# A change to a kernel

A Trainium2 kernel in raw Bass. Each change is traced through the code before it is run; then its result is given, and at the end why.

## The inputs

From the reference program:

~~~python
kernel_name = 'mk_adaln_ffn_d2_seqx_r4_01d0be'
~~~

The reference program's inputs, by name, type and shape:

~~~text
x: float32 [16, 256, 256]
cond_1024: float32 [16, 256]
L0_cond_W: float32 [256, 512]
L0_cond_b: float32 [256]
L0_cond_alpha: float32 [256]
L0_ffn_gate_w: float32 [256, 8]
L0_ffn_gate_b: float32 [8]
L0_ffn_w1: float32 [8, 256, 1024]
L0_ffn_b1: float32 [8, 1024]
L0_ffn_w2: float32 [8, 1024, 256]
L0_ffn_b2: float32 [8, 256]
L1_cond_router_w: float32 [8, 256]
L1_cond_router_t_w: float32 [8, 256]
L1_cond_router_bias: float32 [8]
L1_cond_sw1: float32 [512, 256]
L1_cond_sw3: float32 [512, 256]
L1_cond_sw2: float32 [256, 512]
L1_cond_rw1: float32 [8, 128, 256]
L1_cond_rw2: float32 [8, 256, 128]
L1_ffn_w1: float32 [1024, 256]
L1_ffn_b1: float32 [1024]
L1_ffn_w2: float32 [256, 1024]
L1_ffn_b2: float32 [256]
~~~

## The kernel

This version passes the check below. Parts that the changes do not touch are left out, as marked.

~~~python
from contextlib import ExitStack
import concourse.bass as bass
from concourse import mybir
P = 128
BATCH, STEPS, D = 16, 256, 256
N = BATCH * STEPS
TILES = N // P
STEPS_PER_TILE = P // BATCH
DC = D // P
E = 8
F = 1024
FC = F // P
HS = 512
HSC = HS // P
GT = 4
GROUPS = TILES // GT
GN = GT * P
RING = 4
ADDED = GROUPS // 2
# ... lines 20 to 49 left out
AX = mybir.AxisListType
F32 = mybir.dt.float32
F16 = mybir.dt.float16
# ... lines 53 to 55 left out
U8 = mybir.dt.uint8
# ... lines 57 to 59 left out
STEP_GROUPS = (range(0, 2), range(2, 4), range(4, 8))
STEPS_M = len(STEP_GROUPS)
HALF_STEP = 2 * GT
# ... lines 63 to 66 left out
ROW_BUFS = 4
# ... lines 68 to 71 left out
DEFERRED = 4
def unit_order():
    order = []
    outputs = lambda g: [(g, 2 * HSC + q) for q in range(GT)]
# ... lines 76 to 81 left out
    for n in range(0, len(tail), 2):
        order += tail[n:n + 2] + rest[n:n + 2]
    return order + rest[len(tail):]
ORDER = unit_order()
UNIT = dict(enumerate(ORDER))
TAIL_UNIT = ORDER.index((GROUPS - 1, 2))
LAST_PART = ORDER.index((GROUPS - 1, 2 * HSC - 1)) + 1
def output_unit(g, q):
    return ORDER.index((g, 2 * HSC + q))
# ... lines 91 to 96 stand in the diff
C_SLOT_TILE = 0
C_BASE = C_SLOT_TILE + SLOT_TILES
C_FLOOR = C_BASE + E
# ... lines 100 to 102 left out
C_TOKEN = C_LANE + 1
# ... lines 104 to 106 left out
def build_program(nc, zT, xn, h0T, WT, b_row, alphaT, gate_wT, gate_b, w1T, b1T, w2T, b2, rwT, rtwT, rbias,
                  sw1T, sw3T, sw2T, rw1T, rw2T, fw1n, fb1T, fw2n, fb2, const, pads_d, rows_d, results_d, mrows_d, mresults_d, rweights_d, out):
    ctx = ExitStack()
    with ctx:
        def sb(name, shape, dt):
            return ctx.enter_context(nc.sbuf_tensor(name, shape, dt))
        def sem(name):
            return ctx.enter_context(nc.semaphore(name))
        ps = ctx.enter_context(nc.psum_tensor("ps", [P, 8, 512], F32))
# ... lines 116 to 123 left out
        def carve(a):
            at = [0]
            def part(n, dt=F32):
                size = n if dt == F32 else n // 2
                piece = a[:, at[0]:at[0] + size]
                at[0] += size
                assert at[0] <= a.shape[-1], at
                return piece if dt == F32 else piece.bitcast(dt)
            return part
        part = carve(area)
        x1 = part(TILES * D).rearrange("p (j d) -> p j d", d=D)
        y = part(TILES * D).rearrange("p (j d) -> p j d", d=D)
# ... lines 136 to 148 stand in the diff
        rs2 = vs[:, 1, 0:D]
        diag = vs[:, 2, 0:DC * P].rearrange("p (c n) -> p c n", c=DC)
        part_ = carve(y[:, TILES - GT:].rearrange("p q d -> p (q d)"))
# ... lines 152 to 154 left out
        bq2 = part(D)
        r_m1, r_k1, r_half = (part(STEP_TILES).rearrange("p (t a) -> p t a", a=1) for n in range(3))
        r_gate, slot_m = (part(2 * STEP_TILES).rearrange("p (k t a) -> p k t a", k=2, a=1) for n in range(2))
        work = sb("work", [P, 9216], F32)
        part = carve(work[:])
# ... lines 160 to 169 left out
        part = carve(work[:])
# ... lines 171 to 184 left out
        zero_rows = work[:, zero_at:zero_at + ROW].rearrange("p (q n) -> p q n", q=SQ)
        hrow = work[:, hrow_at:].bitcast(F16).rearrange("p (t n) -> p t n", t=HELD * RING)
        hrow_out = work[:, hrow_at:].rearrange("p (t n) -> p t n", t=HELD * RING)
# ... lines 188 to 190 left out
        part = carve(lane[:])
        xT = part(2 * 2 * DC * ST, F16).rearrange("p (b s k n) -> p b s k n", b=2, s=2, k=DC)
# ... lines 193 to 200 stand in the diff
        obuf_flat = part(2 * SQ * D)
        obuf = obuf_flat.rearrange("p (b q d) -> p b q d", b=2, q=SQ)
        stage_flat = stage[:].rearrange("p b n -> p (b n)")
        part = carve(stage_flat)
        mw_words = part(ROW_BUFS * 512).rearrange("p (b n) -> p b n", b=ROW_BUFS)
        mrow = xsn_flat[:, 0:ROW_BUFS * SQ * MROW].rearrange("p (b q n) -> p b q n", b=ROW_BUFS, q=SQ)
        part = carve(obuf_flat)
        mxT = part(2 * 2 * DC * ST, F16).rearrange("p (b s k n) -> p b s k n", b=2, s=2, k=DC)
        wq_words = wq_flat.bitcast(F32)
        part = carve(wq_words[:, 1024:])
        mw = mw_words.bitcast(F16)
# ... lines 212 to 214 left out
        hid_words = hid.rearrange("p s f n -> p (s f n)").bitcast(F32)
        part = carve(hid_words)
        mout = part(TILE_BUFS * SQ * D).rearrange("p (b q d) -> p b q d", b=TILE_BUFS, q=SQ)
# ... lines 218 to 223 stand in the diff
        h0 = sb("h0", [P, DC, BATCH], F32)
        alpha = sb("alpha", [P, DC], F32)
# ... lines 226 to 250 left out
        place = sb("place", [P, LATE, 1], F32)
# ... lines 252 to 257 left out
        inv = sb("inv", [P, 2], F32)
        sw = sb("sw", [P, FC + DC], F32)
        swr = sb("swr", [P, FC + DC], F32)
# ... lines 261 to 266 stand in the diff
        hmax = sb("hmax", [P, FC], F32)
        rtw = sb("rtw", [P, DC, E], F32)
        rw = sb("rw", [P, DC, E], F32)
        rw_s = sb("rw_s", [P, 2, DC, E], F16)
# ... lines 271 to 289 left out
        identb = sb("identb", [P, P], BF16)
# ... lines 291 to 333 left out
        bq2_in = sem("bq2_in")
# ... lines 335 to 348 left out
        out_done = sem("out_done")
# ... lines 350 to 386 left out
        bq_ready = sem("bq_ready")
# ... lines 388 to 393 left out
        wt_cp = sem("wt_cp")
        yq_m = sem("yq_m")
        yq_n = sem("yq_n")
        yq_p = sem("yq_p")
        inv_ready = sem("inv_ready")
        mx_ps = sem("mx_ps")
        x_out = sem("x_out")
        xb_ready = sem("xb_ready")
        last_out = sem("last_out")
# ... lines 403 to 408 stand in the diff
        hb_qd = sem("hb_qd")
        ob_ps = sem("ob_ps")
        ob_s = sem("ob_s")
        ob = sem("ob")
        count = {"v": 0}
        def link(dve, ins):
            count["v"] += 1
            ins.then_inc(vchain, 1)
            dve.wait_ge(vchain, count["v"])
        CH = 1024 // STEPS_PER_TILE
        def w_chunk(i, s, part):
            c, n = s // STEPS_PER_TILE, s % STEPS_PER_TILE
            at = 1024 * (c % 2) + CH * n
# ... lines 422 to 426 left out
        def route_op(dve, b, n):
            wide = [P, RING, E]
# ... lines 429 to 440 left out
            elif n in (1, 7):
                dve.tensor_reduce(m1[:], sel[:], AX.X, ALU.max).then_inc(route_step, 1)
            elif n in (2, 8):
                dve.tensor_tensor(t8[:, 0], sel[:], m1[:].broadcast_to(wide), ALU.is_equal).then_inc(route_step, 1)
            elif n in (3, 9):
                dve.tensor_tensor(t8[:, 0], t8[:, 0], pr, ALU.mult).then_inc(route_step, 1)
            elif n in (4, 10):
                dve.tensor_reduce(k1[:], t8[:, 0], AX.X, ALU.max).then_inc(route_step, 1)
# ... lines 449 to 464 left out
            elif n == 15:
                dve.tensor_reduce(slot[:], t8[:], AX.X, ALU.add).then_inc(route_step, 1)
            elif n == 16:
                dve.tensor_tensor(base[:], RANKS[:, RING * E:], base[:], ALU.add).then_inc(route_step, 1)
            else:
                if b >= HELD:
                    dve.wait_ge(row_out[b % HELD], 2 * RING * 16 * (b // HELD))
                at = RING * (b % HELD)
# ... lines 473 to 485 left out
        def early_table_op(dve, n, t, base):
# ... lines 487 to 494 left out
            elif n == 1:
                dve.tensor_scalar(full[:], full[:], MAGIC, MAGIC, ALU.add, ALU.subtract).then_inc(step, 1)
# ... lines 497 to 502 left out
            elif n == 5:
                dve.tensor_reduce(now[:, 0], past[:, 0:K, 0:E], AX.X, ALU.add).then_inc(step, 1)
            elif n == 6:
                dve.tensor_tensor(past[:, 0:K, 0:E], past[:, 0:K, 0:E], jumps(K, E), ALU.mult).then_inc(step, 1)
            elif n == 7:
                dve.tensor_reduce(now[:, 1], past[:, 0:K, 0:E], AX.X, ALU.add).then_inc(step, 1)
# ... lines 509 to 515 left out
        def late_table_op(dve, n, t):
            step, ready, experts, rooms = t
            now = tile_f[:, :, EARLY:]
            whole, half = place[:, 0:LATE_WHOLE], place[:, LATE_WHOLE:]
# ... lines 520 to 554 left out
            elif n == 15:
                ins = dve.tensor_tensor(jump[:], seg_at[:, 1:], seg_at[:, 0:SEGS], ALU.subtract)
# ... lines 557 to 560 left out
            elif n == 18:
                ins = dve.scalar_tensor_tensor(whole, number(LATE_WHOLE), pairs[:, 0:1], number(LATE_WHOLE), ALU.min, ALU.add)
            elif n == 19:
                ins = dve.tensor_scalar(half, number(HALF_TILES), pairs[:, 1:2], None, ALU.add)
            elif n == 20:
                ins = dve.tensor_tensor(*past_ends(LATE, seg_ends[:], place[:]), ALU.is_le)
            elif n == 21:
                ins = dve.tensor_reduce(now[:, 0], past[:], AX.X, ALU.add)
            elif n == 22:
                ins = dve.scalar_tensor_tensor(now[:, 0], past[:, :, E - 1:E], -float(E), now[:, 0], ALU.mult, ALU.add)
            elif n == 23:
                ins = dve.tensor_tensor(past[:], past[:], jumps(LATE, SEGS), ALU.mult)
            elif n == 24:
                ins = dve.tensor_reduce(now[:, 1], past[:], AX.X, ALU.add)
            elif n == 25:
                ins = dve.scalar_tensor_tensor(now[:, 1], now[:, 1], seg_at[:, 0:1], place[:], ALU.add, ALU.add)
# ... lines 577 to 583 left out
        def is_tile(n, k):
            return isinstance(n, int) and n == k
# ... lines 586 to 589 left out
        def stored_by(n):
            return 16 * sum(blocks_of(k) for k in range(n % 2, n + 1, 2))
        def psh(b):
            return ps[:, b].bitcast(F16)
        def unit_bank(v):
            return 4 + v % 4 if v < TILES_FROM else 5 + v % 3
# ... lines 596 to 603 stand in the diff
            pe.wait_ge(mw_used, 11)
            for k in range(DC):
                for c in range(FC):
                    last = pe.transpose(psb(3 + k)[:, c * P:(c + 1) * P],
                                        wq_n[:, 0, c * D + k * P:c * D + (k + 1) * P], identb[:])
# ... lines 609 to 641 left out
        def hid_of(g):
            if g <= DEFERRED:
                return hid1
            at = 2 * (g - DEFERRED - 1)
# ... lines 646 to 650 left out
        def mixture_pe(pe):
# ... lines 652 to 657 left out
            def transposes(g):
                rows_ = xrow[g // 4][:, g % 4].bitcast(F16)
                for s in range(2):
                    if g:
                        pe.wait_ge(xs_T, 2 * g - 1 + s)
                    for h in range(2):
                        pe.wait_ge(xn_lo if s else xn_hi, 2 * g + h + 1)
                        for k in range(DC):
                            for q in range(2 * h, 2 * h + 2):
                                last = pe.transpose(psh(s)[:, k * GN + q * P:k * GN + (q + 1) * P],
                                                    rows_[:, q, s * D + k * P:s * D + (k + 1) * P], identh[:])
                    last.then_inc(in_T, 1)
            def router(g):
# ... lines 671 to 674 left out
                for q in range(GT):
                    at = (GT * (g - STEP_GROUPS[m][0]) + q) * E
# ... lines 677 to 716 left out
            def units(a, b):
# ... lines 718 to 743 left out
            def tile_transposes(n):
# ... lines 745 to 747 left out
                rows_, wide = mrow[:, n % ROW_BUFS].bitcast(F16), P * blocks_of(n)
# ... lines 749 to 786 left out
        def mixture_act(act):
            def input_hi(g):
                for i in (2 * g, 2 * g + 1):
                    h = slice(2 * (i % 2), 2 * (i % 2) + 2)
                    act.wait_ge(x_in[i % 4], 16 * (i // 4) + 16)
                    act.activation(xrow[g // 4][:, g % 4, h].bitcast(F16)[:, :, 0:D], x1[:, 2 * i:2 * i + 2], ACT.Copy,
                                   scale=A_SCALE).then_inc(xn_hi, 1)
# ... lines 794 to 887 left out
        def mix_route_op(dve, m, n):
# ... lines 889 to 969 left out
            else:
                at = first_tile(m)
                ins = dve.tensor_copy(mslot_of[:, :, at:at + T].rearrange("p k (j a) -> p k j a", a=1), slot_m[:, :, 0:T])
            ins.then_inc(router_step, 1)
        def mixture_dve(dve):
# ... lines 975 to 1013 left out
            def units(a, b):
# ... lines 1015 to 1068 left out
            def tile_lo(n):
                wide = P * blocks_of(n)
                dve.wait_ge(mhi, n + 1)
                dve.scalar_tensor_tensor(mhid[:, n % 2, 1, 0:wide], mv[:, n % 2, 0:wide], V_SCALE, mhid[:, n % 2, 0, 0:wide],
                                         ALU.mult, ALU.subtract).then_inc(mlo, 1)
            def tile_out(n):
# ... lines 1075 to 1079 left out
                dve.tensor_tensor(mout[:, b, 0:q], ps[:, 3 + n % 2, 0:q * D].rearrange("p (q d) -> p q d", q=q),
                                  mgate[:, n % GATE_BUFS, 0:q].broadcast_to([P, q, D]), ALU.mult).then_inc(mout_set, 1)
# ... lines 1082 to 1091 left out
            def combine(g):
# ... lines 1093 to 1096 left out
                dve.tensor_tensor_reduce(yg, yg, routed[b][:, :, 1], scale=1.0, scalar=-FAR, op0=ALU.add, op1=ALU.max,
                                         accum_out=ymax[:, g:g + 1]).then_inc(combined, 1)
            tile_out(SLOT_TILES - 1)
            for v in range(TAIL_UNIT, UNITS * GROUPS):
                shared(v)
                if UNIT[v] == (GROUPS - 1, 5):
                    combine(0)
                if v == LAST_PART:
# ... lines 1105 to 1220 stand in the diff
            link(dve, dve.tensor_scalar(b, b, MAGIC, MAGIC, ALU.add, ALU.subtract))
            return dve.tensor_tensor(b, b, scale, ALU.mult)
# ... lines 1223 to 1246 stand in the diff
            link(dve, dve.tensor_tensor(hmax[:], hmax[:], fb1[:], ALU.add))
            dve.tensor_reduce(pmax[:, 1:2], hmax[:], AX.X, ALU.max).then_inc(mx_in, 1)
            dve.wait_ge(mx_ps, 2)
            link(dve, dve.tensor_reduce(gmax[:, 1:2], ps[:, 7, 0:P], AX.X, ALU.max))
# ... lines 1251 to 1301 stand in the diff
                pool.wait_ge(router_step, MIX_OPS * (step_of(g) + 1))
                pool.wait_ge(xn_lo, 2 * g + 2)
                pool.wait_ge(tok_set, 1 + g // 4)
                for k in range(2):
                    for q in range(GT):
                        at = GT * g + q
                        pool.indirect_dma_start(out=rows_flat, in_=xrow[g // 4][:, g % 4, q], in_offset=None,
                                                out_offset=bass.IndirectOffsetOnAxis(ap=mslot_of[:, k, at:at + 1], axis=0))\
                            .then_inc(moved[g // 2], 16)
            for n in range(SLOT_TILES):
# ... lines 1312 to 1314 left out
                for q in range(blocks_of(n)):
                    pool.indirect_dma_start(out=mresults_d, in_=mout[:, b, q], in_offset=None,
                                            out_offset=bass.IndirectOffsetOnAxis(ap=mdest[:, n % GATE_BUFS, q], axis=0))\
                        .then_inc(mstored[b], 16)
        def ffn_pool(pool):
            pool.wait_ge(lo1, HSC * GROUPS)
# ... lines 1321 to 1334 stand in the diff
                tile(n, n // 2, n % 2)
            with eng.Fori(0, LOOPED // 2) as i:
# ... lines 1337 to 1352 left out
        def experts_pe(pe):
            pe.wait_ge(w_lo, STEPS)
            pe.wait_ge(table_ready, 1)
            def tile(n, m, p):
# ... lines 1357 to 1360 left out
                wide, xrows = P * blocks_of(n), rows_T(n, p)
# ... lines 1362 to 1384 left out
        def experts_act(act):
            def tile(n, m, p):
                for f in range(FC):
# ... lines 1388 to 1392 left out
                    wide = P * blocks_of(n)
                    act.activation(v4[:, f % 4, 0:wide], ps[:, f % 4, 0:wide], ACT.Relu, bias=b1_now[:, p, f:f + 1],
                                   scale=A_SCALE / W_SCALE).then_inc(l1_v, 1)
            slot_tiles(act, tile)
        def all_rows_out(eng, batches):
            for b in range(batches - HELD, batches):
                eng.wait_ge(row_out[b % HELD], 2 * RING * 16 * (b // HELD + 1))
        def split_piece(dve, c):
# ... lines 1401 to 1405 left out
            src = stage[:, c % 2]
            if c < 3:
                hi, lo = (shw[:, s, 1024 * c:1024 * (c + 1)] for s in range(2))
            elif c < 5:
                hi, lo = (rws[:, :, D * s + P * (c - 3):D * s + P * (c - 2)] for s in range(2))
                src = src.rearrange("p (e h) -> p e h", e=E)
            else:
                hi, lo = (rws[:, 4 * (c - 5):4 * (c - 4), 2 * D + D * s:3 * D + D * s] for s in range(2))
                src = src.rearrange("p (e d) -> p e d", d=D)
            link(dve, dve.tensor_scalar(hi, src, W_SCALE, None, ALU.mult))
            dve.scalar_tensor_tensor(lo, src, W_SCALE, hi, ALU.mult, ALU.subtract).then_inc(mw_used, 1)
# ... lines 1417 to 1438 left out
        def experts_dve(dve):
# ... lines 1440 to 1449 left out
            def tile(n, m, p):
                if not is_tile(n, 0):
                    results(n - 1, m - 1 + p, 1 - p)
                for f in range(FC):
# ... lines 1454 to 1456 left out
                    wide = P * blocks_of(n)
# ... lines 1458 to 1481 left out
                if isinstance(n, int):
                    at = n - FIRST_JOB
# ... lines 1484 to 1496 left out
        def rows_to_scatter(pool, b):
            pool.wait_ge(route_step, ROUTE_OPS * (b + 1))
            pool.wait_ge(row_cp, 2 * RING * (b + 1))
            half = slice(RING * (b % HELD), RING * (b % HELD) + RING)
            if b >= HELD:
                pool.wait_ge(row_out[b % HELD], 2 * RING * 16 * (b // HELD))
            at = C_TOKEN + RING * b
# ... lines 1504 to 1576 left out
        block = ctx.enter_context(nc.Block())
        @block.sync
        def _(sp):
            def load_w(i, j):
                src = (w1T, w2T)[j // 2][bass.ds(i, 1)].rearrange("a p n -> p (a n)")
# ... lines 1582 to 1628 left out
            def bias(e, p):
# ... lines 1630 to 1646 left out
            def tile(n, m, p):
# ... lines 1648 to 1652 left out
                first, last = is_tile(n, 0), is_tile(n, SLOT_TILES - 1)
# ... lines 1654 to 1656 left out
                if more:
                    ahead = room(n + 2)
# ... lines 1659 to 1666 left out
                if isinstance(n, int) and FIRST_JOB <= n < JOBS:
                    at = n - FIRST_JOB
# ... lines 1669 to 1674 left out
            sp.dma_start(bq2, fb2.broadcast_to([P, D])).then_inc(bq2_in, 16)
            def load_x1(i):
                half = slice(2 * i, 2 * i + 2)
# ... lines 1678 to 1687 left out
            for g in range(ADDED):
                sp.dma_start(out[:, GT * g:GT * g + GT], x1[:, GT * g:GT * g + GT]).then_inc(x_out, 16)
            def pad_rows_out():
                rows_flat = mrows_d.rearrange("r s n -> (r s) n")
                sp.wait_ge(ends_ready, 1)
                for e in range(E):
                    end = sp.value_load(mends[0:1, e:e + 1], min_val=0, max_val=ROOMS * ST - ST)
                    sp.dma_start(rows_flat[bass.ds(end, ST)], pads_d[e]).then_inc(padded, 16)
            def load_rows_of(n):
# ... lines 1697 to 1710 left out
                src = mrows_d.rearrange("r (q p) n -> (r q) p n", q=SQ)[bass.ds(r, blocks)]
                if by_dma(n):
                    sp.dma_start(mtail[:, b // 2, 0:blocks], src[:, :, D:].rearrange("q p n -> p q n"))\
                      .then_inc(mtail_in[b // 2], 16)
                    sp.dma_start_transpose(mixT(n)[1].rearrange("p s k n -> p (s k) n"),
                                           src.rearrange("q p n -> (q p) n")[:, 0:D].bitcast(F16)).then_inc(mrow_in[b], 16)
                else:
                    sp.dma_start(mrow[:, b, 0:blocks], src.rearrange("q p n -> p q n")).then_inc(mrow_in[b], 16)
            def load_weights_of(n):
# ... lines 1720 to 1723 left out
                sp.dma_start(mw_words[:, b], rweights_d[bass.ds(e, 1)].rearrange("a p n -> p (a n)")).then_inc(mw_ready[b], 16)
# ... lines 1725 to 1739 left out
            for g in range(GROUPS):
                b = g % ROUTED_BUFS
                if g >= ROUTED_BUFS:
                    sp.wait_ge(combined, g - ROUTED_BUFS + 1)
# ... lines 1744 to 1752 stand in the diff
            pool.memset(b_mat, 0.0).then_inc(const0, 1)
            pool.memset(hring[:, 1], 0.0).then_inc(const0, 1)
# ... lines 1755 to 1763 left out
            pool.tensor_copy(identb[:], ident[:]).then_inc(idents, 1)
# ... lines 1765 to 1780 left out
        def _(act):
# ... lines 1782 to 1786 left out
            def weight_hi(i, s):
                if s % STEPS_PER_TILE == 0:
                    act.wait_ge(piece_in[s // STEPS_PER_TILE % 2], 32 * i + 16 * (s // (2 * STEPS_PER_TILE)) + 16)
                act.activation(w_chunk(i, s, 0), w_raw(s), ACT.Copy, scale=W_SCALE).then_inc(w_hi, 1)
            def step(i, s, last_tile=False):
                j, c = s // STEPS_PER_TILE, (s % STEPS_PER_TILE) * BATCH
                act.wait_ge(pre_ready, 32 * i + s + 1)
                act.activation(gate[:, :, :, 1], ps[:, 2 * (j % 2):2 * (j % 2) + 2, c:c + BATCH], ACT.Tanh,
                               scale=0.5 / PRE_SCALE).then_inc(gate_ready, 1)
# ... lines 1796 to 1800 left out
                act.activation(h32, u[:, :, :, 1], ACT.Tanh, scale=0.5).then_inc(h32_ready, 1)
# ... lines 1802 to 1812 left out
            def spread(j):
                act.activation(zs[:, j % 2].rearrange("p s c b v -> p c s b v")[:, :, :, :, 0],
                               z[:, j % RING].rearrange("p c (s b) -> p c s b", b=BATCH), ACT.Copy).then_inc(zs_ready, 1)
# ... lines 1816 to 1829 left out
        def _(dve):
# ... lines 1831 to 1837 left out
            dve.scalar_tensor_tensor(wh_lo, wst[:, 0:2], W_SCALE, wh_hi, ALU.mult, ALU.subtract).then_inc(prep, 1)
# ... lines 1839 to 1845 left out
            dve.tensor_tensor(h_lo, h0[:], h_hi, ALU.subtract).then_inc(lo_ready, 1)
# ... lines 1847 to 1898 left out
        def _(pe):
# ... lines 1900 to 1913 left out
            def logits(half, t):
                at = t % RING * E
# ... lines 1916 to 1920 left out
            def step(i, s, last_tile=False):
                j, c = s // STEPS_PER_TILE, (s % STEPS_PER_TILE) * BATCH
                half, b = j % 2, 2 * (j % 2)
# ... lines 1924 to 1932 left out
                for m in range(DC):
                    for k in range(DC):
                        last = pe.matmul(ps[:, b + m, c:c + BATCH], wh_hi[:, k, m * P:(m + 1) * P],
                                         hring[:, prev, 1, k, pc:pc + BATCH], start=False, stop=(k == DC - 1),
                                         skip_group_check=True)
# ... lines 1938 to 2032 left out
~~~

## The check

Each version is built for the chip and then run in the instruction-level simulator with its race detector on. The run must end, and the outputs must be finite and agree with the reference within bounds. A version can fail by a data race, a semaphore race, a deadlock, NaN or inf, wrong values, a read of memory that it has not written, or a refusal by the build. The simulator fills memory that was never written with NaN and refuses most reads of bytes that still belong to an earlier tile.

## Change 1, to the kernel above

~~~diff
--- before.py
+++ after.py
@@ -91,6 +91,30 @@
 def tile_units(n):
     upto = lambda n: TILES_FROM + min(2 * n, 8 + (TAIL_UNIT - TILES_FROM - 8) * n // SLOT_TILES)
     return range(upto(n), upto(n + 1))
+BY_POSITION = (0, 2, 1, 3, 4, 6, 5, 7)
+POSITION = {g: p for p, g in enumerate(BY_POSITION)}
+BLOCKS = ((0, 2), (1, 3), (4, 6), (5,), (7,))
+HELD_SUMS = (0, None, 1, None, None)
+OUT_BANK = (4, 4, 4, 4, 6)
+ROUND16 = 1024.0
+def sum_units():
+    order = [(0, 0), (0, 1)]
+    for f in range(2, FC):
+        order += [(0, f), (1, f - 2)]
+    order += [(2, 0), (1, FC - 2), (2, 1), (1, FC - 1)]
+    for f in range(2, FC):
+        order += [(2, f), (3, f - 2)]
+    return order + [(3, FC - 2), (3, FC - 1)]
+def is_held(n):
+    return n % 2 == 0
+SUM_UNITS = sum_units()
+TRANSPOSES_AT = {0: 2, 1: 3, 8: 4, 10: 5, 12: 6, 14: 7}
+QUANTISED_HERE = 4
+QUANTISED_AT = {2: 5, 4: 6, 6: 7}
+def held_upto(u):
+    return sum(is_held(n) for n, f in SUM_UNITS[:u])
+def halves_upto(i):
+    return sum(2 * len(b) for b in BLOCKS[:i])
 MIX_SCALE = W_SCALE * A_SCALE
 V_SCALE = 4.0
 OUT_SCALE = W_SCALE * V_SCALE
@@ -136,13 +160,13 @@
         late = part(GROUPS * 2 * DC * GN, F16)
         xs = late.rearrange("p (g s k n) -> p g s k n", g=GROUPS, s=2, k=DC)
         yqT = late[:, 0:DC * N].bitcast(BF16).rearrange("p (k n) -> p k n", k=DC)
-        vq_flat = late[:, DC * N:6 * DC * FC * P].bitcast(U8)
-        vq = vq_flat.rearrange("p (g f n) -> p g f n", g=2, f=FC)
-        y8 = vq_flat.rearrange("p (g n) -> p g n", g=GROUPS)
-        hq1_flat = late[:, 6 * DC * FC * P:]
+        yq16 = late[:, DC * N:].rearrange("p (g n) -> p g n", g=GROUPS)
+        yq = late[:, DC * N:].bitcast(BF16).rearrange("p (g n) -> p g n", g=GROUPS)
+        y_flat = y.rearrange("p j d -> p (j d)")
+        V16 = [y_flat[:, a:a + 4096].bitcast(F16).rearrange("p (f n) -> p f n", f=FC) for a in (0, 4096)]
+        V = [y_flat[:, a:a + 4096].bitcast(BF16).rearrange("p (f n) -> p f n", f=FC) for a in (0, 4096)]
         hid1 = part(2 * HSC * GN, F16).rearrange("p (s c n) -> p s c n", s=2, c=HSC)
         xsn_flat = part(GROUPS // 2 * GT * MROW)
-        yqn = xsn_flat.bitcast(BF16)
         vs_flat = part(3 * GN)
         vs = vs_flat.rearrange("p (b n) -> p b n", b=3)
         h0rep = vs[:, 0, 0:DC * P].rearrange("p (c n) -> p c n", c=DC)
@@ -193,8 +217,6 @@
         w1qT = part(DC * F, BF16).rearrange("p (k f) -> p k f", k=DC)
         w2qT = xT.rearrange("p b s k n -> p (b s k n)").bitcast(BF16).rearrange("p (f d) -> p f d", f=FC)
         hid = part(2 * FC * ST, F16).rearrange("p (s f n) -> p s f n", s=2, f=FC)
-        hq = [a.bitcast(BF16).rearrange("p (f n) -> p f n", f=FC)
-              for a in (hid.rearrange("p s f n -> p (s f n)"), hq1_flat)]
         v_flat = part(4 * ST)
         v4 = v_flat.rearrange("p (b n) -> p b n", b=4)
         v32 = v_flat.rearrange("p (b n) -> p b n", b=2)
@@ -218,6 +240,11 @@
         mhid = part(2 * 2 * ST, F16).rearrange("p (b s n) -> p b s n", b=2, s=2)
         routed = [a.rearrange("p (q k d) -> p q k d", q=GT, k=2)
                   for a in (xsn_flat[:, 0:2 * GT * D], xsn_flat[:, 2 * GT * D:4 * GT * D], stage_flat, wq_words, hid_words)]
+        hid1_words = hid1.rearrange("p s c n -> p (s c n)").bitcast(F32)
+        held_sums = [[work[:, 1024 * f:1024 * (f + 1)] for f in range(FC)],
+                     [a[:, 1024 * n:1024 * (n + 1)] for a, count in ((stage_flat, 2), (hid1_words, 2), (xsn_flat, 4))
+                      for n in range(count)]]
+        late_out = work[:, 0:4 * GT * D].rearrange("p (g q d) -> p g q d", g=GROUPS - ADDED, q=GT)
         xg_tail = sb("xg_tail", [P, 2, SQ, 2], F32)
         xg_dest = xg_tail[:, :, :, 1]
         ones = sb("ones", [P, P], F32)
@@ -261,6 +288,7 @@
         fb1 = sb("fb1", [P, FC], F32)
         sc1 = sb("sc1", [P, FC], F32)
         imax = sb("imax", [P, FC, 4], F32)
+        round16 = sb("round16", [P, 1], F32)
         ymax = sb("ymax", [P, GROUPS], F32)
         pmax = sb("pmax", [P, 2], F32)
         gmax = sb("gmax", [P, 2], F32)
@@ -403,6 +431,7 @@
         yq_ps = sem("yq_ps")
         yq_T = sem("yq_T")
         ia_ps = sem("ia_ps")
+        ia_held = sem("ia_held")
         ia_mx = sem("ia_mx")
         hb_ps = sem("hb_ps")
         hb_h = sem("hb_h")
@@ -596,8 +625,6 @@
         LAST_IN_4 = max(v for v in range(TILES_FROM) if unit_bank(v) == 4)
         def same_bank(v):
             return max((u for u in range(max(v - 4, 0), v) if unit_bank(u) == unit_bank(v)), default=None)
-        def is_last(g):
-            return isinstance(g, int) and g == GROUPS - 1
         def psb(b, n=1):
             return ps[:, b:b + n].rearrange("p b n -> p (b n)").bitcast(BF16)
         def weights_transposed(pe):
@@ -1105,116 +1132,148 @@
                     combine(1)
             for g in range(2, GROUPS):
                 combine(g)
-        def ffn_groups(eng, group):
-            for g in range(GROUPS):
-                group(g, g % 2)
-        def wait_rounded(eng, g, f):
-            eng.wait_ge(hb_qd, FC * g + f + 1)
+        def first_quantised(p):
+            return yq[:, p].rearrange("p (q d) -> p q d", d=D)
+        def banks(u):
+            return ps[:, 2 * (u % 3):2 * (u % 3) + 2].rearrange("p b n -> p (b n)")
+        def ahead(i, f):
+            if HELD_SUMS[i] is not None:
+                return []
+            width, todo = len(BLOCKS[i]), []
+            if i == 1 and f + 2 < FC:
+                todo = [(1, f + 2)]
+            elif i == 3:
+                todo = [(3, f + 4) if f + 4 < FC else (4, f - 4)]
+            elif i == 4 and f + 4 < FC:
+                todo = [(4, f + 4)]
+            return todo
         def ffn_pe(pe):
             pe.wait_ge(first_read, 2 * HSC * GROUPS)
             pe.wait_ge(out_read, GT * GROUPS)
-            def transposes(g):
-                if g < 2:
-                    pe.wait_ge(yq_n, g + 1)
+            def transposes(p):
+                if p < QUANTISED_HERE:
+                    pe.wait_ge(yq_n, p + 1)
                 else:
-                    pe.wait_ge(yq_p, g - 1)
-                    pe.wait_ge(yq_T, g - 1)
+                    pe.wait_ge(yq_p, p - QUANTISED_HERE + 1)
+                if p >= 2:
+                    pe.wait_ge(yq_T, p - 1)
                 for k in range(DC):
                     for q in range(GT):
-                        at = (g % 2) * GT * D + q * D + k * P
-                        last = pe.transpose(psb(5 + g % 2)[:, k * GN + q * P:k * GN + (q + 1) * P], yqn[:, at:at + P],
-                                            identb[:])
+                        last = pe.transpose(psb(6 + p % 2)[:, k * GN + q * P:k * GN + (q + 1) * P],
+                                            first_quantised(p)[:, q, k * P:(k + 1) * P], identb[:])
                 last.then_inc(yq_ps, 1)
-            def row_max(n):
-                pe.wait_ge(yq_T, 2 * n + 1)
-                for f in range(FC):
-                    if FC * n + f >= 2:
-                        pe.wait_ge(ia_mx, FC * n + f - 1)
-                    for m in range(2):
-                        if f == 0 and m == 1:
-                            pe.wait_ge(yq_T, 2 * n + 2)
-                        for k in range(DC):
-                            last = pe.matmul(ps[:, 2 * (f % 2) + m], w1qT[:, k, f * P:(f + 1) * P],
-                                             yqT[:, k, (2 * n + m) * GN:(2 * n + m + 1) * GN],
-                                             start=(k == 0), stop=(k == DC - 1))
-                    last.then_inc(ia_ps, 1)
-                    if f in (2, 5) and 2 * n + 2 + f // 5 < GROUPS:
-                        transposes(2 * n + 2 + f // 5)
+            def sums(u):
+                n, f = SUM_UNITS[u]
+                if u == 2:
+                    pe.wait_ge(wt_cp, 5)
+                if u >= 3:
+                    pe.wait_ge(ia_mx, u - 2)
+                    if is_held(SUM_UNITS[u - 3][0]):
+                        pe.wait_ge(ia_held, held_upto(u - 2))
+                for m in range(2):
+                    if f == 0:
+                        pe.wait_ge(yq_T, 2 * n + m + 1)
+                    for k in range(DC):
+                        last = pe.matmul(ps[:, 2 * (u % 3) + m], w1qT[:, k, f * P:(f + 1) * P],
+                                         yqT[:, k, (2 * n + m) * GN:(2 * n + m + 1) * GN],
+                                         start=(k == 0), stop=(k == DC - 1))
+                last.then_inc(ia_ps, 1)
             def largest(k):
                 pe.wait_ge(mx_in, k + 1)
                 pe.matmul(ps[:, 7, 0:P], pmax[:, k:k + 1].broadcast_to([P, P]), ident[:], start=True, stop=True)\
                   .then_inc(mx_ps, 1)
-            largest(0)
-            for g in range(2):
-                transposes(g)
-            for n in range(GROUPS // 2):
-                row_max(n)
             pe.wait_ge(diag_ready, DC)
             for k in range(DC):
                 last = pe.matmul(ps[:, 4, k * P:(k + 1) * P], ones[:], diag[:, k], start=True, stop=True)
             last.then_inc(wt_ps, 1)
+            largest(0)
+            for p in range(2):
+                transposes(p)
+            for u in range(len(SUM_UNITS)):
+                sums(u)
+                if u in TRANSPOSES_AT:
+                    transposes(TRANSPOSES_AT[u])
+            hidden_users = {b: ("sums", len(SUM_UNITS) - 1 + b // 2) for b in range(4)}
+            out_users = {}
+            at = {"hidden": 0, "halves": 0}
+            def hidden(i, f):
+                width = len(BLOCKS[i])
+                first = at["hidden"] % 4
+                at["hidden"] += width
+                for b in range(first, first + width):
+                    kind, n = hidden_users[b]
+                    pe.wait_ge(ia_mx if kind == "sums" else hb_h, n)
+                    hidden_users[b] = ("block", FC * i + f + 1)
+                for m in range(width):
+                    p = POSITION[BLOCKS[i][m]]
+                    for k in range(DC):
+                        last = pe.matmul(ps[:, first + m], w1qT[:, k, f * P:(f + 1) * P],
+                                         yqT[:, k, GN * p:GN * (p + 1)], start=(k == 0), stop=(k == DC - 1))
+                last.then_inc(hb_ps, 1)
+            def output(i, f):
+                first, halves = OUT_BANK[i], 2 * len(BLOCKS[i])
+                pe.wait_ge(hb_qd, FC * i + f + 1)
+                for h in range(halves):
+                    if f == 0 and first + h in out_users:
+                        pe.wait_ge(ob_s, out_users[first + h])
+                    for q in (2 * h, 2 * h + 1):
+                        last = pe.matmul(ps[:, first + h, (q % 2) * D:(q % 2 + 1) * D],
+                                         V[i % 2][:, f, q * P:(q + 1) * P], w2qT[:, f], start=(f == 0 and q % 2 == 0),
+                                         stop=(f == FC - 1), skip_group_check=True)
+                    if f == FC - 1:
+                        last.then_inc(ob_ps, 1)
+                        at["halves"] += 1
+                        out_users[first + h] = at["halves"]
+            for f in range(2):
+                hidden(1, f)
             largest(1)
-            pe.wait_ge(ia_mx, FC * GROUPS // 2)
-            def hidden(g, f):
-                if not (is_tile(g, 0) and f < 4):
-                    pe.wait_ge(hb_h, FC * g + f - 3)
-                for k in range(DC):
-                    last = pe.matmul(ps[:, f % 4], w1qT[:, k, f * P:(f + 1) * P], yqT[:, k, bass.ds(GN * g, GN)],
-                                     start=(k == 0), stop=(k == DC - 1))
-                last.then_inc(hb_ps, 1)
-            def output(buf, f, q):
-                return pe.matmul(ps[:, 4 + 2 * buf + q // 2, (q % 2) * D:(q % 2 + 1) * D],
-                                 hq[buf][:, f, q * P:(q + 1) * P], w2qT[:, f], start=(f == 0 and q % 2 == 0),
-                                 stop=(f == FC - 1), skip_group_check=True)
-            def group(g, buf):
-                if not is_tile(g, 0) and not is_tile(g, 1):
-                    pe.wait_ge(ob_s, 2 * (g - 1))
-                if is_last(g):
-                    for half in range(2):
-                        for f in range(FC):
-                            if half == 0:
-                                wait_rounded(pe, g, f)
-                            for q in (2 * half, 2 * half + 1):
-                                last = output(buf, f, q)
-                        last.then_inc(ob_ps, 1)
-                else:
-                    for f in range(FC):
-                        hidden(g + 1, f)
-                        wait_rounded(pe, g, f)
-                        for q in range(GT):
-                            last = output(buf, f, q)
-                            if f == FC - 1 and q % 2:
-                                last.then_inc(ob_ps, 1)
-            for f in range(FC):
-                hidden(0, f)
-            ffn_groups(pe, group)
+            for i in range(len(BLOCKS)):
+                for f in range(FC):
+                    if i == 2 and f < 4:
+                        hidden(3, f)
+                    for a in ahead(i, f):
+                        hidden(*a)
+                    output(i, f)
         def ffn_act(act):
-            def transposed(g):
-                act.wait_ge(yq_ps, g + 1)
-                act.activation(yqT[:, :, g * GN:(g + 1) * GN], psb(5 + g % 2).rearrange("p (k n) -> p k n", k=DC),
+            def transposed(p):
+                act.wait_ge(yq_ps, p + 1)
+                act.activation(yqT[:, :, p * GN:(p + 1) * GN], psb(6 + p % 2).rearrange("p (k n) -> p k n", k=DC),
                                ACT.Copy).then_inc(yq_T, 1)
-            act.wait_ge(inv_ready, 1)
-            def quantised(g):
-                act.activation(y8[:, g], y[:, GT * g:GT * g + GT].rearrange("p q d -> p (q d)"), ACT.Relu,
-                               scale=inv[:, 0:1]).then_inc(yq_m, 1)
-            for g in range(GROUPS):
-                quantised(g)
-                if g == 1:
-                    transposed(0)
-                if g == 1 or g >= 3:
-                    transposed(g if g == 1 else g - 1)
-            transposed(GROUPS - 1)
             act.wait_ge(wt_ps, 5)
             act.activation(rs2, ps[:, 4, 0:D], ACT.Copy).then_inc(wt_cp, 1)
+            def quantised(p):
+                g = BY_POSITION[p]
+                act.activation(yq16[:, p], y[:, GT * g:GT * g + GT].rearrange("p q d -> p (q d)"), ACT.Relu,
+                               scale=inv[:, 0:1], bias=round16[:]).then_inc(yq_m, 1)
+            act.wait_ge(inv_ready, 1)
+            quantised(QUANTISED_HERE)
+            for p in range(2):
+                transposed(p)
+            for u, (n, f) in enumerate(SUM_UNITS):
+                if u in QUANTISED_AT:
+                    quantised(QUANTISED_AT[u])
+                if is_held(n):
+                    act.wait_ge(ia_ps, u + 1)
+                    act.activation(held_sums[n // 2][f], banks(u), ACT.Copy).then_inc(ia_held, 1)
+                if u in TRANSPOSES_AT:
+                    transposed(TRANSPOSES_AT[u])
             act.wait_ge(bq_ready, 2)
-            def group(g, buf):
+            at = {"hidden": 0, "units": 0}
+            for i in range(len(BLOCKS)):
+                width = len(BLOCKS[i])
                 for f in range(FC):
-                    act.wait_ge(hb_ps, FC * g + f + 1)
-                    if not is_tile(g, 0) and not is_tile(g, 1):
-                        wait_rounded(act, g - 2, f)
-                    act.activation(vq[:, buf, f], ps[:, f % 4], ACT.Relu, scale=sc1[:, f:f + 1],
+                    if HELD_SUMS[i] is None:
+                        first = at["hidden"] % 4
+                        at["hidden"] += width
+                        at["units"] += 1
+                        act.wait_ge(hb_ps, at["units"])
+                        src = ps[:, first:first + width].rearrange("p b n -> p (b n)")
+                    else:
+                        src = held_sums[HELD_SUMS[i]][f]
+                    if i >= 2 and f == 0:
+                        act.wait_ge(ob_ps, halves_upto(i - 1))
+                    act.activation(V16[i % 2][:, f, 0:width * GN], src, ACT.Relu, scale=sc1[:, f:f + 1],
                                    bias=fb1[:, f:f + 1]).then_inc(hb_h, 1)
-            ffn_groups(act, group)
         def round_bias(dve, b, scale, r):
             link(dve, dve.reciprocal(r, scale))
             link(dve, dve.tensor_tensor(b, b, r, ALU.mult))
@@ -1223,24 +1282,27 @@
         def ffn_dve(dve):
             dve.wait_ge(combined, GROUPS)
             dve.tensor_reduce(pmax[:, 0:1], ymax[:], AX.X, ALU.max).then_inc(mx_in, 1)
+            link(dve, dve.memset(round16[:], ROUND16))
             dve.wait_ge(mx_ps, 1)
             link(dve, dve.tensor_reduce(gmax[:, 0:1], ps[:, 7, 0:P], AX.X, ALU.max))
             link(dve, dve.tensor_scalar(gmax[:, 0:1], gmax[:, 0:1], 1.0 / 3.0, EPS_QUANT, ALU.mult, ALU.max))
             link(dve, dve.tensor_scalar(gmax[:, 0:1], gmax[:, 0:1], 1.0 / 255.0, None, ALU.mult))
             link(dve, dve.reciprocal(inv[:, 0:1], gmax[:, 0:1]))
             dve.tensor_scalar(inv[:, 0:1], inv[:, 0:1], 1.0 / 3.0, None, ALU.mult).then_inc(inv_ready, 1)
-            for g in range(2):
-                dve.wait_ge(yq_m, g + 1)
-                dve.tensor_copy(yqn[:, g * GT * D:(g + 1) * GT * D], y8[:, g]).then_inc(yq_n, 1)
+            dve.wait_ge(inv_ready, 1)
+            def quantised(p):
+                g = BY_POSITION[p]
+                link(dve, dve.tensor_scalar(yq16[:, p], y[:, GT * g:GT * g + GT].rearrange("p q d -> p (q d)"),
+                                            inv[:, 0:1], ROUND16, ALU.mult, ALU.add))
+                dve.tensor_scalar(yq[:, p], yq16[:, p], ROUND16, ROUND16, ALU.max, ALU.subtract).then_inc(yq_n, 1)
+            for p in range(QUANTISED_HERE):
+                quantised(p)
             link(dve, dve.tensor_scalar(sc1[:], sw[:, 0:FC], gmax[:, 0:1], None, ALU.mult))
             round_bias(dve, fb1[:], sc1[:], vs[:, 0, 0:FC]).then_inc(bq_ready, 1)
-            for n in range(GROUPS // 2):
-                for f in range(FC):
-                    dve.wait_ge(ia_ps, FC * n + f + 1)
-                    dve.tensor_reduce(imax[:, f, n:n + 1],
-                                      ps[:, 2 * (f % 2):2 * (f % 2) + 2].rearrange("p b n -> p (b n)"),
-                                      AX.X, ALU.max).then_inc(ia_mx, 1)
-            dve.wait_ge(ia_mx, FC * GROUPS // 2)
+            for u, (n, f) in enumerate(SUM_UNITS):
+                dve.wait_ge(ia_ps, u + 1)
+                dve.tensor_reduce(imax[:, f, n:n + 1], banks(u), AX.X, ALU.max).then_inc(ia_mx, 1)
+            dve.wait_ge(ia_mx, len(SUM_UNITS))
             dve.wait_ge(bq_ready, 1)
             link(dve, dve.tensor_reduce(hmax[:], imax[:], AX.X, ALU.max))
             link(dve, dve.tensor_tensor(hmax[:], hmax[:], sc1[:], ALU.mult))
@@ -1251,51 +1313,52 @@
             link(dve, dve.tensor_scalar(gmax[:, 1:2], gmax[:, 1:2], EPS_QUANT, 1.0 / 255.0, ALU.max, ALU.mult))
             link(dve, dve.reciprocal(inv[:, 1:2], gmax[:, 1:2]))
             link(dve, dve.tensor_scalar(sc1[:], sc1[:], inv[:, 1:2], None, ALU.mult))
-            dve.tensor_scalar(fb1[:], fb1[:], inv[:, 1:2], None, ALU.mult).then_inc(bq_ready, 1)
-            def outputs(g, buf, half, part):
-                xh = x1[:, bass.ds(GT * g + 2 * half, 2)]
-                wide = [P, 2, D]
-                stored_here = isinstance(g, int) and g >= ADDED
-                th = y[:, GT * g + 2 * half:GT * g + 2 * half + 2] if stored_here else xh
-                if part == 0:
-                    dve.wait_ge(ob_ps, 2 * g + half + 1)
-                    dve.tensor_tensor(th, ps[:, 4 + 2 * buf + half].rearrange("p (q d) -> p q d", q=2),
-                                      rs2.rearrange("p (a d) -> p a d", a=1).broadcast_to(wide), ALU.mult).then_inc(ob_s, 1)
+            dve.tensor_scalar(fb1[:], fb1[:], inv[:, 1:2], ROUND16, ALU.mult, ALU.add).then_inc(bq_ready, 1)
+            def hidden(i, f):
+                n = len(BLOCKS[i]) * GN
+                dve.wait_ge(hb_h, FC * i + f + 1)
+                dve.tensor_scalar(V[i % 2][:, f, 0:n], V16[i % 2][:, f, 0:n], ROUND16, ROUND16, ALU.max, ALU.subtract)\
+                   .then_inc(hb_qd, 1)
+            wide = [P, 2, D]
+            def place(i, h):
+                g, q = BLOCKS[i][h // 2], 2 * (h % 2)
+                xh = x1[:, GT * g + q:GT * g + q + 2]
+                return g, xh, xh if g < ADDED else late_out[:, g - ADDED, q:q + 2]
+            def scaled(i, h):
+                g, xh, th = place(i, h)
+                dve.wait_ge(ob_ps, halves_upto(i) + h + 1)
+                dve.tensor_tensor(th, ps[:, OUT_BANK[i] + h].rearrange("p (q d) -> p q d", q=2),
+                                  rs2.rearrange("p (a d) -> p a d", a=1).broadcast_to(wide), ALU.mult).then_inc(ob_s, 1)
+            def added(i, h):
+                g, xh, th = place(i, h)
+                dve.wait_ge(ob_s, halves_upto(i) + h + 1)
+                other = xh
+                if g < ADDED:
+                    other = bq2.rearrange("p (a d) -> p a d", a=1).broadcast_to(wide)
                 else:
-                    dve.wait_ge(ob_s, 2 * g + half + 1)
-                    other = xh if stored_here else bq2.rearrange("p (a d) -> p a d", a=1).broadcast_to(wide)
-                    if stored_here:
-                        dve.wait_ge(xb_ready, g - ADDED + 1)
-                    dve.tensor_tensor(th, th, other, ALU.add).then_inc(ob, 1)
-            def x_with_bias(g):
-                xg_ = x1[:, GT * g:GT * g + GT]
-                dve.tensor_tensor(xg_, xg_, bq2.rearrange("p (a d) -> p a d", a=1).broadcast_to([P, GT, D]), ALU.add)\
-                   .then_inc(xb_ready, 1)
-            def hidden(g, buf, between=None):
+                    dve.wait_ge(xb_ready, g - ADDED + 1)
+                dve.tensor_tensor(th, th, other, ALU.add).then_inc(ob, 1)
+            for f in range(FC):
+                hidden(0, f)
+                if f == 1:
+                    dve.wait_ge(wt_cp, 5)
+                    link(dve, dve.tensor_scalar(rs2, rs2, gmax[:, 1:2], None, ALU.mult))
+                    dve.wait_ge(bq2_in, 16)
+                    round_bias(dve, bq2, rs2, vs[:, 0, 0:D]).then_inc(bq_ready, 1)
+            dve.wait_ge(bq_ready, 3)
+            dve.wait_ge(x_out, 16 * ADDED)
+            for i in range(1, len(BLOCKS)):
+                halves = 2 * len(BLOCKS[i - 1])
                 for f in range(FC):
-                    if f == 0 and not is_tile(g, 0) and not is_tile(g, 1):
-                        dve.wait_ge(ob_ps, 2 * (g - 1))
-                    dve.wait_ge(hb_h, FC * g + f + 1)
-                    dve.tensor_copy(hq[buf][:, f], vq[:, buf, f]).then_inc(hb_qd, 1)
-                    if between and f % 2:
-                        outputs(*between, f // 4, f % 4 // 2)
-            def group(g, buf):
-                if not is_last(g):
-                    hidden(g + 1, 1 - buf, None if is_tile(g, 0) else (g - 1, 1 - buf))
-                    if is_tile(g, 0):
-                        dve.wait_ge(wt_cp, 5)
-                        link(dve, dve.tensor_scalar(rs2, rs2, gmax[:, 1:2], None, ALU.mult))
-                        dve.wait_ge(bq2_in, 16)
-                        round_bias(dve, bq2, rs2, vs[:, 0, 0:D]).then_inc(bq_ready, 1)
-                        dve.wait_ge(bq_ready, 3)
-                        dve.wait_ge(x_out, 16 * ADDED)
-                    elif g <= GROUPS - ADDED:
-                        x_with_bias(ADDED + g - 1)
-            hidden(0, 0)
-            ffn_groups(dve, group)
-            for g in (GROUPS - 2, GROUPS - 1):
-                for n in range(4):
-                    outputs(g, g % 2, n // 2, n % 2)
+                    if 2 * f < halves:
+                        scaled(i - 1, 2 * f)
+                        scaled(i - 1, 2 * f + 1)
+                    elif f - halves // 2 < halves:
+                        added(i - 1, f - halves // 2)
+                    hidden(i, f)
+            for h in range(2):
+                scaled(len(BLOCKS) - 1, h)
+                added(len(BLOCKS) - 1, h)
         def mixture_pool(pool):
             rows_flat = mrows_d.rearrange("r s n -> (r s) n")
             for g in range(GROUPS):
@@ -1321,14 +1384,20 @@
             for c in range(DC):
                 pool.tensor_scalar(diag[:, c], ident[:], sw[:, FC + c:FC + c + 1], None, ALU.mult)\
                     .then_inc(diag_ready, 1)
-            for g in range(2, GROUPS):
-                pool.wait_ge(yq_m, g + 1)
-                pool.wait_ge(yq_ps, g - 1)
-                pool.tensor_copy(yqn[:, (g % 2) * GT * D:(g % 2 + 1) * GT * D], y8[:, g]).then_inc(yq_p, 1)
+            for p in range(QUANTISED_HERE, GROUPS):
+                pool.wait_ge(yq_m, p - QUANTISED_HERE + 1)
+                pool.tensor_scalar(yq[:, p], yq16[:, p], ROUND16, ROUND16, ALU.max, ALU.subtract).then_inc(yq_p, 1)
+            pool.wait_ge(bq_ready, 3)
+            for g in range(ADDED, GROUPS):
+                xg_ = x1[:, GT * g:GT * g + GT]
+                pool.tensor_tensor(xg_, xg_, bq2.rearrange("p (a d) -> p a d", a=1).broadcast_to([P, GT, D]), ALU.add)\
+                    .then_inc(xb_ready, 1)
             pool.wait_ge(x_out, 16 * ADDED)
-            for g in range(ADDED):
-                pool.wait_ge(ob, 2 * g + 2)
-                pool.dma_start(out[:, GT * g:GT * g + GT], x1[:, GT * g:GT * g + GT], accum_op=ALU.add).then_inc(out_done, 16)
+            for i in range(2):
+                for m, g in enumerate(BLOCKS[i]):
+                    pool.wait_ge(ob, halves_upto(i) + 2 * m + 2)
+                    pool.dma_start(out[:, GT * g:GT * g + GT], x1[:, GT * g:GT * g + GT], accum_op=ALU.add)\
+                        .then_inc(out_done, 16)
             pool.wait_ge(out_done, 16 * ADDED)
         def slot_tiles(eng, tile):
             for n in range(JOBS):
@@ -1744,9 +1813,11 @@
                 src = mresults_d[2 * GN * g:2 * GN * (g + 1)].rearrange("(q p k) d -> p q (k d)", p=P, k=2)
                 sp.dma_start(routed[b].rearrange("p q k d -> p q (k d)"), src).then_inc(routed_in[b], 16)
             sp.wait_ge(x_out, 16 * ADDED)
-            for n in range(2 * ADDED, 2 * GROUPS):
-                sp.wait_ge(ob, n + 1)
-                sp.dma_start(out[:, 2 * n:2 * n + 2], y[:, 2 * n:2 * n + 2]).then_inc(last_out, 16)
+            for i in range(2, len(BLOCKS)):
+                for h in range(2 * len(BLOCKS[i])):
+                    g, q = BLOCKS[i][h // 2], 2 * (h % 2)
+                    sp.wait_ge(ob, halves_upto(i) + h + 1)
+                    sp.dma_start(out[:, GT * g + q:GT * g + q + 2], late_out[:, g - ADDED, q:q + 2]).then_inc(last_out, 16)
             sp.wait_ge(last_out, 32 * (GROUPS - ADDED))
         @block.gpsimd
         def _(pool):
~~~

### Trace

1. The hunks, in order.
- Constants: `BY_POSITION`, `BLOCKS`, `OUT_BANK`, `SUM_UNITS` (32 units), `TRANSPOSES_AT`, `QUANTISED_AT`.
- Views: `yq16`/`yq` on the upper half of `late`; `V16`/`V` on `y`; `vq`, `y8`, `yqn`, `hq` go.
- `held_sums` on `work`, `stage_flat`, `hid1_words`, `xsn_flat`; `late_out` on `work[:, 0:4096]`; new `round16`, semaphore `ia_held`.
- `ffn_pe`: transposes to banks 6/7, sums in `banks(u)` (0-5), hidden in banks 0-3, outputs in banks 4-7; the diag matmul moves first.
- `ffn_act`: quantises positions 4-7, copies held sums out of PSUM, writes `V16`.
- `ffn_dve`: quantises 0-3, reduces `banks(u)`, rounds `V`, `scaled`/`added`.
- `ffn_pool`: rounds `yq`, adds `bq2` to `x1`. Sync: stores from `late_out`.

2. Shapes. `late` holds 8·2·2·512 = 16384 F16; `yqT` takes 8192, `yq16` is [8, 1024], matching GT·D = 1024. `y_flat` is 8192 words; each `V16` is 8192 F16 = [8, 1024]. `held_sums[0]` needs 8192 of 9216 words of `work`. `hid1_words` is 2048 words, two pieces. `xsn_flat` needs 4096 words, which `routed` already carves from it. All fit.

3. `SUM_UNITS` by hand: u0 (0,0), u1 (0,1), u2 (0,2), u3 (1,0), u4 (0,3), u5 (1,1), … u12 (0,7), u13 (1,5), u14 (2,0), u15 (1,6), u16 (2,1), u17 (1,7), u18 (2,2), u19 (3,0), … u28 (2,7), u29 (3,5), u30 (3,6), u31 (3,7). Bank pairs: u%3 = 0 gives banks 0-1, 1 gives 2-3, 2 gives 4-5.

4. Who reads `banks(u)` for a held unit? Two engines:
- ScalarE: `act.wait_ge(ia_ps, u + 1)` then `act.activation(held_sums[n // 2][f], banks(u), ACT.Copy)`.
- VectorE: `dve.wait_ge(ia_ps, u + 1)` then `dve.tensor_reduce(imax[...], banks(u), ...)`.

Both are released by the same increment of `ia_ps`. ScalarE never waits on `ia_mx` in this loop, and VectorE never waits on `ia_held`. For u = 0 both read banks 0-1 on all 128 partitions. The other ScalarE instructions before the copy (the copy into `rs2`, `quantised(4)`, `transposed(0)`, `transposed(1)`) wait on `wt_ps`, `inv_ready` and `yq_ps`; of VectorE's work `yq_ps` = 2 needs nothing later than `yq_n` = 2, which VectorE raises before its reduces begin. So no chain puts reduce 0 before copy 0 or the reverse.

5. Is read against read a fault? The Trainium skill, page "PSUM — Partial Sum Buffer", states that two engines on the same bank and quadrant at once raise a collision error, a ScalarE read with a VectorE read included, and that colliding readers mostly get wrong data. The removed `row_max` had one reader of these banks, VectorE, while ScalarE read banks 5/6 in `transposed`. The change therefore adds an unordered pair on one bank for each of the 16 held units (n = 0 and n = 2), starting with u = 0. This is a PSUM bank conflict, present in the semaphore graph on every schedule.

6. Bank reuse by PE in `sums`. Unit u overwrites the banks of u−3: `pe.wait_ge(ia_mx, u - 2)` covers reduce u−3. For u = 3, `held_upto(1)` = 1 covers copy 0; for u = 5, `held_upto(3)` = 3 covers copy 2. For u = 2, bank 4 held the diag product, read into `rs2`; `pe.wait_ge(wt_cp, 5)` closes it. Earlier users of bank 4 are covered by `first_read` and `out_read` at the head of `ffn_pe`.

7. Banks 6/7. `largest(0)` writes bank 7; VectorE reduces it before `inv_ready` and before `yq_n`, so `transposes(1)` behind `yq_n` ≥ 2 is ordered. `transposes(p)` for p ≥ 2 waits `yq_T` ≥ p−1, the copy of p−2. `largest(1)` waits `mx_in` = 2, after all reduces, so after sums of n = 3, which waited `yq_T` = 8. Bank 7 is free there.

8. Deadlock among transposes? Position 4 is issued after u = 8 and needs `yq_p` ≥ 1, so `yq_m` ≥ 1, raised by `quantised(4)` before the loop. Positions 5, 6, 7 are quantised at u = 2, 4, 6 and transposed after u = 10, 12, 14. n = 1 at u = 3 needs `yq_T` 3 and 4, copied at u = 0 and 1. n = 2 at u = 14 needs 5 and 6 (u = 8, 10); n = 3 at u = 19 needs 7 and 8 (u = 12, 14). No cycle forms.

9. Hidden banks. `hidden(1,0)` takes banks 0-1 with `ia_mx` ≥ 31 (u30, not held); `hidden(1,1)` takes 2-3 with `ia_mx` ≥ 32 (u31). Held u27? u27 is (3,4); u28 (2,7) is held, in banks 2-3, and u31 waited `held_upto(29)` = 16 for it. Block 1 uses 16 bank turns, so block 3 starts at bank 0. In block 0, `ahead(0, f)` returns `[]`; `hidden(1, f+2)` comes at i = 1 and waits `hb_h` ≥ 8+f+1. ScalarE's counters run (1,0..7), (3,0..7), (4,0..7), the same order PE issues. `hidden(3,0)` at i = 2 waits `hb_h` ≥ 15, from (1,6). The counts agree.

10. Output banks. Block 0 at f = 0 writes banks 4-7 after `hb_qd` ≥ 1, behind `bq_ready` = 2, so after all reduces and the read of bank 7. The last held copy from banks 4-5 is u26, ahead of ScalarE's `V16` writes and covered by u29's wait. Block 1 waits `ob_s` ≥ 1..4; VectorE runs `scaled(0,0)`, `scaled(0,1)`, `hidden(1,0)`, `scaled(0,2)`, `scaled(0,3)`, none needing block 1's output. Block 4 in banks 6-7 waits `ob_s` 11, 12 from block 2. `start=True` on even q only is the one-clear-per-bank idiom.

11. `V16` overlays `y`. Its first write follows `bq_ready` = 2, after all sums, hence after all eight quantisations read `y`. Reuse for i ≥ 2 waits `ob_ps` ≥ `halves_upto(i - 1)`, the end of block i−2, which used the same buffer. Closed.

12. `late_out` overlays `held_sums[0][0..3]`, read by ScalarE in block 0. First write is `scaled(2, 0)`, behind `ob_ps` ≥ 9, long after `hb_h` = 8. `held_sums[1]` overlays `routed`, finished by `combined` = GROUPS before `inv_ready`.

13. GpSimd adds to `x1` groups 4-7 after `bq_ready` = 3; `x_out` reads groups 0-3 only. `added` waits `xb_ready` ≥ g−3. Accumulating stores go in order 0, 2, 1, 3 at `ob` ≥ 2, 4, 6, 8, matching `place`. `last_out` totals 8·16 = 128 = 32·4.

14. Values. F16 has spacing 1 on [1024, 2048), so adding 1024 rounds to an integer; max then subtract gives 0..255, exact in BF16. `round16` is set by a linked memset before `inv_ready`. The in-place F16 to BF16 operations have equal element size and the same pattern. Whether the builder refuses any of them is not shown by the printed lines.

15. Weighing. The counts, reuse waits and values close. The one open fault is step 4-5: ScalarE's held copy and VectorE's max reduce read the same PSUM banks with nothing between them, first at u = 0 in banks 0-1. The remaining doubt is whether the race detector flags two reads. The forecast is a failure by PSUM bank conflict.

Verdict before the run: it fails with a data race (chance of passing: 22 in 100).

### Result

The version failed with a data race.

~~~text
PsumBankConflict: PSUM bank conflict (core 0): Activation READ(ps) and the earlier DVE READ(ps) both use PSUM bank 0, partitions 0-31, and nothing orders them: the earlier instruction is DVE instruction #2685 and engine Activation is only synchronized with DVE instructions through #2675.
Prior Instruction I-13147 : DVE TensorReduce wait:S[ia_ps]>=1 out=[dt.float32@imax_set:[[32, 128], [1, 1]]] in=[dt.float32@ps_set:[[4096, 128], [1, 1024]]] op=AluOpType.max axis=AxisListType.X  update:S[ia_mx]++1
Current Instruction I-8006 : ACT Activation wait:S[ia_ps]>=1 out=[dt.float32@work_set:[[9216, 128], [1, 1024]]] in=[dt.float32@ps_set:[[4096, 128], [1, 1024]], 0, 1, 0] func=ActivationFunctionType.Copy  update:S[ia_held]++1
~~~

## Trying a fix

Steps 4 and 5 found it: ScalarE's copy into `work`, released by `ia_ps`, meets VectorE's max reduce #2685, released by `ia_ps` >= 1, in PSUM bank 0. ScalarE knows VectorE only through #2675. Each held copy needs its own reduce's `ia_mx` count; VectorE then need not wait.

~~~diff
--- before.py
+++ after.py
@@ -1255,4 +1255,5 @@
                 if is_held(n):
                     act.wait_ge(ia_ps, u + 1)
+                    act.wait_ge(ia_mx, u + 1)
                     act.activation(held_sums[n // 2][f], banks(u), ACT.Copy).then_inc(ia_held, 1)
                 if u in TRANSPOSES_AT:
~~~

Reduce u raises `ia_mx` to u + 1, so copy u starts after it, for all 16 held units; unit u + 3 still waits for both. Reduce u needs only sums u, whose waits on `ia_held` and `yq_T` concern earlier ScalarE work, so no cycle forms. The increments of `ia_mx` all come from VectorE in order, so no semaphore race. The remaining risk is a later fault in the `V16`, `late_out` or left-out overlays that this stop hid. Chance of passing: 82 in 100.

The patched version passed the check.

The run confirms that the added `ia_mx` wait removes the conflict, and that nothing later which the first stop hid fails the check; the patched version was not run on a chip. The patch cures the fault and keeps the whole change. It gives up the overlap of a held unit's reduce with its copy, which was the fault itself. The kept `ia_ps` wait orders nothing more, since reduce u already waited for that count.

## Why change 1 failed

The deciding rule is in the message and in the Trainium skill, page "PSUM — Partial Sum Buffer": two engines must not use one bank and quadrant at once, even when both only read. Before the change VectorE alone read these sums. The page reports a collision error and mostly wrong read data on trn2, so on a chip the run could raise that error and return wrong data whenever the two reads overlap.

The trace in hindsight. Steps 4 and 5 decided it, and they hold. The result settles the doubt of step 15: the check flags two reads.

Step 12 is false in one point: `held_sums[1]` does not lie on `routed` alone. Its pieces 2 and 3 are on `hid1_words`, which `routed` does not use, so the reason given does not reach them.

Step 6 rested on left-out lines for `first_read`, `out_read` and the first four `wt_cp` increments. Step 14 left the builder open; the version was built and reached the simulator. The trace named no second fault, and the patched version met none.

To carry over. When a change adds a second engine that reads a PSUM bank and quadrant another engine already reads, check that a wait, or a chain of waits, orders the two reads, or that one reader uses an SBUF copy; a shared wait on the producer's semaphore orders neither against the other.
